# Reordering the start-up phase: weight loads split over two DMA queues, and the scale, bias and high/low-half preparation interleaved across the engines

A Trainium2 kernel in raw Bass, reviewed for correctness before it was run.

## The reference

~~~python
import numpy as np
import jax
import jax.numpy as jnp
def _softmax(x, axis=-1):
    return jax.nn.softmax(x, axis=axis)
def _gelu(x):
    return jax.nn.gelu(x, approximate=True)
def _silu(x):
    return jax.nn.silu(x)
def _sigmoid(x):
    return jax.nn.sigmoid(x)
def _layernorm(x, axis=-1, eps=1e-05):
    m = jnp.mean(x, axis=axis, keepdims=True)
    v = jnp.var(x, axis=axis, keepdims=True)
    return (x - m) / jnp.sqrt(v + eps)
def _scatter_add(tgt, idx, src, axis=0):
    return tgt.at[idx].add(src)
def _segment_sum(src, seg, n):
    return jax.ops.segment_sum(src, seg, n)
kernel_name = 'mk_cond_resid_d1_seqx_r2_bba3f0'
def setup_inputs(seed: int=0):
    np.random.seed(seed)
    _w = jnp.asarray
    def _rec_inputs():
        import jax
        import jax.numpy as jnp
        _rk = jax.random.key(seed)
        x = -0.000125 + 0.9999 * jax.random.normal(jax.random.fold_in(_rk, 1), (16, 512, 512), jnp.float32)
        _lenS = 512 - jax.random.randint(jax.random.fold_in(_rk, 7), (16,), 0, max(1, 512 // 4) + 1, jnp.int32)
        _lenS2 = 512 - jax.random.randint(jax.random.fold_in(_rk, 8), (16,), 0, max(1, 512 // 4) + 1, jnp.int32)
        cond_1024 = -0.00493535 + 1.00056 * jax.random.normal(jax.random.fold_in(_rk, 11), (16, 512), jnp.float32)
        return (x, cond_1024)
    x, cond_1024 = _rec_inputs()
    def _L0_cond_setup():
        import jax, jax.numpy as jnp
        import numpy as np
        import math
        N, T, D, H = (64, 256, 512, 512)
        key = jax.random.key(seed)
        k1, k2, k3, k4 = jax.random.split(key, 4)
        x = jax.random.normal(k1, (N, T, D), dtype=jnp.float32)
        h0 = jax.random.normal(k2, (N, H), dtype=jnp.float32)
        Wx = jax.random.normal(k3, (D, 4 * H), dtype=jnp.float32) / math.sqrt(D)
        Wh = jax.random.normal(k4, (H, 4 * H), dtype=jnp.float32) / math.sqrt(H)
        b = jnp.zeros((4 * H,), dtype=jnp.float32)
        return {'x': x, 'h0': h0, 'Wx': Wx, 'Wh': Wh, 'b': b}
    _L0_cond_all = _L0_cond_setup()
    _L0_cond_in = {k: v for k, v in _L0_cond_all.items() if k in ('Wx', 'Wh', 'b')}
    del _L0_cond_all
    return {'x': x, 'cond_1024': cond_1024, 'L0_cond_Wx': _L0_cond_in['Wx'], 'L0_cond_Wh': _L0_cond_in['Wh'], 'L0_cond_b': _L0_cond_in['b']}
def reference(x, cond_1024, L0_cond_Wx, L0_cond_Wh, L0_cond_b):
    import jax
    import jax.numpy as jnp
    def _L0_cond_ref(x, h0, Wx, Wh, b):
        import jax, jax.numpy as jnp
        import numpy as np
        import math
        N, T, D, H = (64, 256, 512, 512)
        Hdim = h0.shape[1]
        xW = jnp.einsum('ntd,dg->ntg', x, Wx) + b
        def step(carry, xw_t):
            prev_h, prev_c = carry
            a = xw_t + prev_h @ Wh
            i = jax.nn.sigmoid(a[:, :Hdim])
            f = jax.nn.sigmoid(a[:, Hdim:2 * Hdim])
            o = jax.nn.sigmoid(a[:, 2 * Hdim:3 * Hdim])
            g = jnp.tanh(a[:, 3 * Hdim:])
            next_c = f * prev_c + i * g
            next_h = o * jnp.tanh(next_c)
            return ((next_h, next_c), next_h)
        c0 = jnp.zeros_like(h0)
        _, hs = jax.lax.scan(step, (h0, c0), jnp.swapaxes(xW, 0, 1))
        return jnp.swapaxes(hs, 0, 1)
    x = x + _L0_cond_ref(x, cond_1024, L0_cond_Wx, L0_cond_Wh, L0_cond_b)
    return x
_drawn_inputs = setup_inputs
def setup_inputs(seed=0):
    import zlib
    import numpy as np
    out = dict(_drawn_inputs(seed))
    spreads = {'L0_cond_b': (0.0, 0.1)}
    factors = {}
    for name, (base, spread) in spreads.items():
        noise = np.random.default_rng([zlib.crc32(name.encode()), seed]).standard_normal(out[name].shape)
        drawn = base * np.exp(spread * noise) if base else spread * noise
        out[name] = jnp.asarray(drawn.astype(out[name].dtype))
    for name, factor in factors.items():
        out[name] = (out[name] * factor).astype(out[name].dtype)
    return out
~~~

## The kernel before

This version passed the check below.

~~~python
from contextlib import ExitStack
import concourse.bass as bass
from concourse import mybir
ALU = mybir.AluOpType
ACT = mybir.ActivationFunctionType
AX = mybir.AxisListType
F32 = mybir.dt.float32
F16 = mybir.dt.float16
I32 = mybir.dt.int32
TINY = 2.0 ** -60
G, Q, C, B = 4, 4, 4, 16
NG = 2
CHUNK = 16
QUARTER = 4
QUARTERS = CHUNK // QUARTER
GATE_ORDER = (3, 1, 0, 2)
def lstm_kernel(nc, x, h0, wx, wh, bias, out):
    P, T = out.shape[0], out.shape[1]
    F = C * B
    CHUNKS = T // CHUNK
    HALF = CHUNK // 2
    GL = 256
    assert P == 128 and T % CHUNK == 0 and CHUNKS >= 2 and x.shape[1] == T
    with ExitStack() as ctx:
        def sb(name, shape, dt):
            return ctx.enter_context(nc.sbuf_tensor(name, shape, dt))
        def psum(name, shape, dt):
            return ctx.enter_context(nc.psum_tensor(name, shape, dt))
        def sem(name):
            return ctx.enter_context(nc.semaphore(name))
        w32 = {k: sb(f"{k}32", [128, C, NG * Q, GL], F32) for k in ("wx", "wh")}
        w_high = {k: sb(f"{k}_high", [128, C, NG * Q, GL], F16) for k in ("wx", "wh")}
        w_low = {k: sb(f"{k}_low", [128, C, NG * Q, GL], F16) for k in ("wx", "wh")}
        b_rows = sb("b_rows", [128, NG, GL], F32)
        h0_feat = sb("h0_feat", [128, C, B], F32)
        ones = sb("ones", [128, 128], F32)
        w_tops = sb("w_tops", [128, 2, C], F32)
        tops = sb("tops", [128, 3], F32)
        bounds = sb("bounds", [128, 3], F32)
        exponents = sb("exponents", [128, 3], I32)
        scale_bits = sb("scale_bits", [128, 3], I32)
        inverse_bits = sb("inverse_bits", [128, 3], I32)
        wx_scale, wh_scale, h0_scale = (scale_bits[:, n:n + 1].bitcast(F32) for n in range(3))
        wx_inverse, wh_inverse = (inverse_bits[:, n:n + 1].bitcast(F32) for n in range(2))
        half_scale = sb("half_scale", [128, 2], F32)
        top_scale = sb("top_scale", [128, 1], F32)
        h0_cap = sb("h0_cap", [128, 1], F32)
        factors = sb("factors", [128, 4], F32)
        x_tops = sb("x_tops", [128, 4], F32)
        x_top = sb("x_top", [128, 1], F32)
        x_bound = sb("x_bound", [128, 1], F32)
        x_exponent = sb("x_exponent", [128, 1], I32)
        x_scale_bits = sb("x_scale_bits", [128, 1], I32)
        acc_scale = sb("acc_scale", [128, 1], F32)
        scales = [sb(f"scales{i}", [128, 4], F32) for i in range(2)]
        inverses = [sb(f"inverses{i}", [128, 4], I32) for i in range(2)]
        x_ring = [sb(f"x_ring{i}", [128, CHUNK, F], F32) for i in range(2)]
        x_halves = sb("x_halves", [128, CHUNK, C, 2, B], F16)
        out_ring = [sb(f"out_ring{i}", [128, HALF, F], F32) for i in range(2)]
        h_halves = [sb(f"h_halves{i}", [128, C, 3, B], F16) for i in range(2)]
        h_feat = [sb(f"h_feat{i}", [128, C, B], F32) for i in range(2)]
        turned = [sb(f"turned{n}", [128, 8, 2, B], F32) for n in range(NG)]
        preact = [sb(f"preact{n}", [128, 8, B], F32) for n in range(NG)]
        gates = [[sb(f"gates{p}{n}", [128, 5, 2 * B], F32) for n in range(NG)] for p in range(2)]
        products = [sb(f"products{n}", [128, 2, 2 * B], F32) for n in range(NG)]
        o_gate = [sb(f"o_gate{n}", [128, 2 * B], F32) for n in range(NG)]
        cell_tanh = [sb(f"cell_tanh{n}", [128, 2 * B], F32) for n in range(NG)]
        acc = [[psum(f"acc{p}{n}", [128, 512], F32) for n in range(NG)] for p in range(2)]
        sums = psum("sums", [128, 512], F32)
        w_loaded = {k: [sem(f"{k}_loaded{c}") for c in range(C)] for k in ("wx", "wh")}
        b_loaded = sem("b_loaded")
        h0_loaded = sem("h0_loaded")
        x_loaded = [sem(f"x_loaded{i}") for i in range(2)]
        out_free = [sem(f"out_free{i}") for i in range(2)]
        ones_ready = sem("ones_ready")
        zeroed = sem("zeroed")
        dve_setup = sem("dve_setup")
        tops_ready = sem("tops_ready")
        sums_ready = sem("sums_ready")
        wx_scale_ready = sem("wx_scale_ready")
        wh_scale_ready = sem("wh_scale_ready")
        wx_high_done = sem("wx_high_done")
        wh_high_done = sem("wh_high_done")
        wx_low_done = sem("wx_low_done")
        wh_low_done = sem("wh_low_done")
        b_ready = sem("b_ready")
        x_tops_done = sem("x_tops_done")
        x_top_ready = sem("x_top_ready")
        x_sum_ready = sem("x_sum_ready")
        x_scale_ready = sem("x_scale_ready")
        scale_step = sem("scale_step")
        x_high_ready = sem("x_high_ready")
        x_ready = sem("x_ready")
        acc_opened = sem("acc_opened")
        bias_placed = sem("bias_placed")
        acc_ready = sem("acc_ready")
        turned_ready = sem("turned_ready")
        preact_ready = sem("preact_ready")
        gates_ready = sem("gates_ready")
        products_ready = sem("products_ready")
        cell_ready = sem("cell_ready")
        cell_tanh_ready = sem("cell_tanh_ready")
        h_high_ready = sem("h_high_ready")
        h_feat_ready = sem("h_feat_ready")
        h_ready = sem("h_ready")
        out_ready = sem("out_ready")
        block = ctx.enter_context(nc.Block())
        @block.sync
        def _(sp):
            sp.dma_start(x_ring[0][:], x[:, 0:CHUNK, :]).then_inc(x_loaded[0], 16)
            for c in range(C):
                sp.dma_start(w32["wx"][:, c], wx[:, c]).then_inc(w_loaded["wx"][c], 16)
            sp.dma_start(x_ring[1][:], x[:, CHUNK:2 * CHUNK, :]).then_inc(x_loaded[1], 16)
            for chunk in range(CHUNKS):
                for half in range(2):
                    first = chunk * CHUNK + half * HALF
                    sp.wait_ge(out_ready, first + HALF)
                    sp.dma_start(out[:, first:first + HALF, :], out_ring[half][:]).then_inc(out_free[half], 16)
                if chunk + 2 < CHUNKS:
                    first = (chunk + 2) * CHUNK
                    sp.dma_start(x_ring[chunk % 2][:], x[:, first:first + CHUNK, :]).then_inc(x_loaded[chunk % 2], 16)
            for half in range(2):
                sp.wait_ge(out_free[half], 16 * CHUNKS + 1)
        @block.gpsimd
        def _(pool):
            pool.memset(ones[:], 1.0).then_inc(ones_ready, 1)
            for p in range(2):
                pool.memset(h_halves[p][:], 0.0).then_inc(zeroed, 1)
                for n in range(NG):
                    pool.memset(gates[p][n][:], 0.0).then_inc(zeroed, 1)
            for half in range(2):
                pool.memset(out_ring[half][:], 0.0).then_inc(out_free[half], 1)
        @block.scalar
        def _(act):
            act.dma_start(b_rows[:], bias).then_inc(b_loaded, 16)
            act.dma_start(h0_feat[:], h0).then_inc(h0_loaded, 16)
            for c in range(C):
                act.dma_start(w32["wh"][:, c], wh[:, c]).then_inc(w_loaded["wh"][c], 16)
            def high_of_w(k, n, c, done):
                act.activation(w_high[k][:, c, :, 0:64], w32[k][:, c, :, 0:64], ACT.Copy, scale=scale_bits[:, n:n + 1].bitcast(F32))
                act.activation(w_high[k][:, c, :, 64:GL], w32[k][:, c, :, 64:GL], ACT.Copy, scale=half_scale[:, n:n + 1])\
                    .then_inc(done, 1)
            act.wait_ge(wx_scale_ready, 1)
            for c in range(C):
                high_of_w("wx", 0, c, wx_high_done)
            act.wait_ge(wh_scale_ready, 1)
            for c in range(C):
                high_of_w("wh", 1, c, wh_high_done)
            def high_of_x(chunk, q):
                steps = slice(QUARTER * q, QUARTER * q + QUARTER)
                act.activation(x_halves[:, steps, :, 0, :], x_ring[chunk % 2][:, steps, :].rearrange("p t (c b) -> p t c b", b=B),
                               ACT.Copy, scale=scales[chunk % 2][:, 0:1]).then_inc(x_high_ready, 1)
            rescale = [act.alloc_register(f"rescale{p}") for p in range(2)]
            b_scale = [act.alloc_register(f"b_scale{p}") for p in range(2)]
            act.wait_ge(x_loaded[0], 16)
            act.wait_ge(x_scale_ready, 1)
            high_of_x(0, 0)
            high_of_x(0, 1)
            act.reg_load(rescale[0], inverses[0][0:1, 3:4])
            act.reg_load(b_scale[0], scales[0][0:1, 3:4].bitcast(I32))
            def place_bias(t):
                for n in range(NG):
                    act.activation(acc[t % 2][n][:, 0:GL], b_rows[:, n], ACT.Copy, scale=b_scale[t // CHUNK % 2])\
                        .then_inc(bias_placed, 1)
            act.wait_ge(b_ready, 1)
            act.wait_ge(acc_opened, 2 * NG)
            place_bias(0)
            for t in range(T):
                par = t % 2
                chunk, at = divmod(t, CHUNK)
                if t + 1 < T:
                    place_bias(t + 1)
                for n in range(NG):
                    act.wait_ge(preact_ready, NG * t + n + 1)
                    act.activation(gates[par][n][:, 1:5, :], preact[n][:].rearrange("p (g c) b -> p g (c b)", g=G), ACT.Tanh,
                                   scale=rescale[chunk % 2]).then_inc(gates_ready, 1)
                for n in range(NG):
                    act.wait_ge(cell_ready, NG * t + n + 1)
                    act.activation(cell_tanh[n][:], gates[1 - par][n][:, 0, :], ACT.Tanh, scale=0.5)\
                        .then_inc(cell_tanh_ready, 1)
                if at in (0, 1):
                    high_of_x(chunk, at + 2)
                if at in (13, 14) and chunk + 1 < CHUNKS:
                    if at == 13:
                        act.wait_ge(x_loaded[(chunk + 1) % 2], 16 * ((chunk + 1) // 2 + 1))
                        act.wait_ge(x_scale_ready, chunk + 2)
                    high_of_x(chunk + 1, at - 13)
                    if at == 14:
                        act.reg_load(rescale[(chunk + 1) % 2], inverses[(chunk + 1) % 2][0:1, 3:4])
                        act.reg_load(b_scale[(chunk + 1) % 2], scales[(chunk + 1) % 2][0:1, 3:4].bitcast(I32))
        @block.tensor
        def _(pe):
            pe.wait_ge(ones_ready, 1)
            pe.wait_ge(x_top_ready, 1)
            pe.matmul(sums[:, 8:9], ones[:], x_top[:], start=True, stop=True).then_inc(x_sum_ready, 1)
            pe.wait_ge(tops_ready, 1)
            pe.matmul(sums[:, 0:1], ones[:], tops[:, 0:1], start=True, stop=True).then_inc(sums_ready, 1)
            pe.wait_ge(tops_ready, 2)
            pe.matmul(sums[:, 1:3], ones[:], tops[:, 1:3], start=True, stop=True).then_inc(sums_ready, 1)
            def input_part(slot, par, n):
                for c in range(C):
                    for w in (w_high["wx"], w_low["wx"]):
                        for j in range(Q):
                            pe.matmul(acc[par][n][32 * j:32 * j + 32, 0:GL], x_halves[:, slot, c], w[:, c, n * Q + j],
                                      start=False, stop=False, skip_group_check=True)
            def recurrent_low(par, n, of):
                for c in of:
                    for j in range(Q):
                        pe.matmul(acc[par][n][32 * j:32 * j + 32, 0:GL], h_halves[1 - par][:, c, 0:2], w_low["wh"][:, c, n * Q + j],
                                  start=False, stop=False, skip_group_check=True)
            def recurrent_high(par, n, of):
                for c in of:
                    for j in range(Q):
                        last = pe.matmul(acc[par][n][32 * j:32 * j + 32, 0:GL], h_halves[1 - par][:, c, 1:3], w_high["wh"][:, c, n * Q + j],
                                         start=False, stop=c == C - 1, skip_group_check=True)
                return last
            pe.wait_ge(wx_low_done, C)
            pe.wait_ge(zeroed, 6)
            for p in range(2):
                for n in range(NG):
                    for j in range(Q):
                        opened = pe.matmul(acc[p][n][32 * j:32 * j + 32, 0:GL], h_halves[0][:, 0, 0:2], w_high["wx"][:, 0, j],
                                           start=True, stop=False, skip_group_check=True)
                    opened.then_inc(acc_opened, 1)
            pe.wait_ge(x_ready, 1)
            for n in range(NG):
                pe.wait_ge(bias_placed, n + 1)
                input_part(0, 0, n)
            pe.wait_ge(wh_low_done, C)
            for t in range(T):
                par = t % 2
                chunk, at = divmod(t, CHUNK)
                pe.wait_ge(h_high_ready, NG * t + 1)
                recurrent_low(par, 0, (0, 1))
                recurrent_low(par, 1, (0, 1))
                pe.wait_ge(h_ready, NG * t + 1)
                recurrent_high(par, 0, (0, 1))
                pe.wait_ge(h_high_ready, NG * t + 2)
                recurrent_low(par, 0, (2, 3))
                pe.wait_ge(h_ready, NG * t + 2)
                recurrent_high(par, 0, (2, 3)).then_inc(acc_ready, 1)
                recurrent_high(par, 1, (0, 1))
                recurrent_low(par, 1, (2, 3))
                recurrent_high(par, 1, (2, 3)).then_inc(acc_ready, 1)
                if at == 9 and chunk + 1 < CHUNKS:
                    pe.wait_ge(x_top_ready, chunk + 2)
                    pe.matmul(sums[:, 8:9], ones[:], x_top[:], start=True, stop=True).then_inc(x_sum_ready, 1)
                if t + 1 < T:
                    if (t + 1) % QUARTER == 0:
                        pe.wait_ge(x_ready, (t + 1) // QUARTER + 1)
                    for n in range(NG):
                        pe.wait_ge(bias_placed, NG * (t + 1) + n + 1)
                        input_part((t + 1) % CHUNK, 1 - par, n)
        @block.vector
        def _(dve):
            count = [0]
            def then(ins):
                count[0] += 1
                ins.then_inc(dve_setup, 1)
                dve.wait_ge(dve_setup, count[0])
            def search_w(k, n, c):
                dve.wait_ge(w_loaded[k][c], 16)
                dve.tensor_reduce(w_tops[:, n, c:c + 1], w32[k][:, c], AX.XY, ALU.max, apply_absolute_value=True)\
                    .then_inc(dve_setup, 1)
                count[0] += 1
            def scale_of(a, b):
                then(dve.tensor_scalar(bounds[:, a:b], sums[:, a:b], TINY, None, ALU.max))
                then(dve.tensor_scalar(exponents[:, a:b], bounds[:, a:b].bitcast(I32), 0x7F800000, None, ALU.bitwise_and))
                dve.tensor_scalar(scale_bits[:, a:b], exponents[:, a:b], -1.0, float((127 + 14 + 127) << 23), ALU.mult, ALU.add)
                then(dve.tensor_scalar(inverse_bits[:, a:b], exponents[:, a:b], float(-(14 << 23)), None, ALU.add))
            def low_of_w(k, n, c, high_done, done):
                dve.wait_ge(high_done, c + 1)
                dve.scalar_tensor_tensor(w_low[k][:, c, :, 0:64], w32[k][:, c, :, 0:64], scale_bits[:, n:n + 1].bitcast(F32),
                                         w_high[k][:, c, :, 0:64], ALU.mult, ALU.subtract)
                dve.scalar_tensor_tensor(w_low[k][:, c, :, 64:GL], w32[k][:, c, :, 64:GL], half_scale[:, n:n + 1],
                                         w_high[k][:, c, :, 64:GL], ALU.mult, ALU.subtract).then_inc(done, 1)
            dve.wait_ge(x_loaded[0], 16)
            dve.tensor_reduce(x_top[:], x_ring[0][:], AX.XY, ALU.max, apply_absolute_value=True).then_inc(x_top_ready, 1)
            dve.wait_ge(zeroed, 6)
            dve.wait_ge(b_loaded, 16)
            dve.tensor_scalar(b_rows[:, :, 64:GL], b_rows[:, :, 64:GL], 0.5, None, ALU.mult).then_inc(b_ready, 1)
            dve.wait_ge(h0_loaded, 16)
            then(dve.tensor_reduce(tops[:, 2:3], h0_feat[:], AX.XY, ALU.max, apply_absolute_value=True))
            for c in range(C):
                search_w("wx", 0, c)
            dve.wait_ge(dve_setup, count[0])
            dve.tensor_reduce(tops[:, 0:1], w_tops[:, 0], AX.X, ALU.max).then_inc(tops_ready, 1)
            search_w("wh", 1, 0)
            dve.wait_ge(sums_ready, 1)
            scale_of(0, 1)
            dve.tensor_scalar(half_scale[:, 0:1], wx_scale, 0.5, None, ALU.mult).then_inc(wx_scale_ready, 1)
            dve.wait_ge(wx_scale_ready, 1)
            for c in range(1, C):
                search_w("wh", 1, c)
                low_of_w("wx", 0, c - 1, wx_high_done, wx_low_done)
            dve.wait_ge(dve_setup, count[0])
            dve.tensor_reduce(tops[:, 1:2], w_tops[:, 1], AX.X, ALU.max).then_inc(tops_ready, 1)
            low_of_w("wx", 0, C - 1, wx_high_done, wx_low_done)
            dve.wait_ge(sums_ready, 2)
            scale_of(1, 3)
            dve.tensor_scalar(half_scale[:, 1:2], wh_scale, 0.5, None, ALU.mult).then_inc(wh_scale_ready, 1)
            dve.tensor_scalar(top_scale[:], wh_scale, 2.0 ** 13, None, ALU.mult)
            dve.tensor_scalar(h0_cap[:], wh_scale, h0_scale, None, ALU.mult)
            dve.tensor_copy(factors[:, 0:1], wx_inverse)
            dve.tensor_scalar(factors[:, 1:2], wh_inverse, 0.5, None, ALU.mult)
            dve.tensor_copy(factors[:, 2:3], wh_inverse)
            then(dve.memset(factors[:, 3:4], 1.0))
            def x_bound_of():
                dve.tensor_scalar(x_bound[:], sums[:, 8:9], TINY, None, ALU.max).then_inc(scale_step, 1)
            def x_exponent_of():
                dve.tensor_scalar(x_exponent[:], x_bound[:].bitcast(I32), 0x7F800000, None, ALU.bitwise_and).then_inc(scale_step, 1)
            def x_scale_of():
                dve.tensor_scalar(x_scale_bits[:], x_exponent[:], -1.0, float((127 + 14 + 127) << 23), ALU.mult, ALU.add)\
                    .then_inc(scale_step, 1)
            def acc_scale_of():
                dve.tensor_scalar(acc_scale[:], x_scale_bits[:].bitcast(F32), wx_scale, top_scale[:], ALU.mult, ALU.min)\
                    .then_inc(scale_step, 1)
            def scales_of(par):
                dve.tensor_scalar(scales[par][:], factors[:], acc_scale[:], None, ALU.mult).then_inc(scale_step, 1)
            def inverses_of(par):
                dve.tensor_scalar(inverses[par][:], scales[par][:].bitcast(I32), -1.0, float(254 << 23), ALU.mult, ALU.add)\
                    .then_inc(x_scale_ready, 1)
            dve.wait_ge(x_sum_ready, 1)
            x_bound_of()
            dve.wait_ge(scale_step, 1)
            x_exponent_of()
            dve.wait_ge(scale_step, 2)
            x_scale_of()
            dve.wait_ge(scale_step, 3)
            acc_scale_of()
            dve.wait_ge(scale_step, 4)
            then(dve.tensor_scalar(acc_scale[:], acc_scale[:], h0_cap[:], None, ALU.min))
            scales_of(0)
            dve.wait_ge(scale_step, 5)
            inverses_of(0)
            dve.wait_ge(x_scale_ready, 1)
            dve.tensor_scalar(h_halves[1][:, :, 1, :], h0_feat[:], scales[0][:, 2:3], None, ALU.mult).then_inc(h_high_ready, NG)
            dve.wait_ge(h_high_ready, NG)
            dve.scalar_tensor_tensor(h_halves[1][:, :, 2, :], h0_feat[:], scales[0][:, 2:3], h_halves[1][:, :, 1, :],
                                     ALU.mult, ALU.subtract).then_inc(h_ready, NG)
            def low_of_x(chunk, q):
                steps = slice(QUARTER * q, QUARTER * q + QUARTER)
                halves = x_halves[:, steps].rearrange("p t c s b -> p (t c) s b")
                dve.wait_ge(x_high_ready, QUARTERS * chunk + q + 1)
                dve.scalar_tensor_tensor(halves[:, :, 1, :], x_ring[chunk % 2][:, steps, :].rearrange("p t (c b) -> p (t c) b", b=B),
                                         scales[chunk % 2][:, 0:1], halves[:, :, 0, :], ALU.mult, ALU.subtract).then_inc(x_ready, 1)
            low_of_x(0, 0)
            low_of_x(0, 1)
            for c in range(C):
                low_of_w("wh", 1, c, wh_high_done, wh_low_done)
            for t in range(T):
                par = t % 2
                chunk, at = divmod(t, CHUNK)
                later = (chunk + 1) % 2
                following = (t + 1) // CHUNK % 2
                nth = [NG * t + n + 1 for n in range(NG)]
                def turn(n):
                    dve.wait_ge(acc_ready, nth[n])
                    dve.transpose(turned[n][:].rearrange("p g s b -> p (g s b)"), acc[par][n][:, 0:GL]).then_inc(turned_ready, 1)
                def add_halves(n):
                    dve.wait_ge(turned_ready, nth[n])
                    dve.tensor_tensor(preact[n][:], turned[n][:, :, 0, :], turned[n][:, :, 1, :], ALU.add).then_inc(preact_ready, 1)
                def gate_products(n):
                    dve.wait_ge(gates_ready, nth[n])
                    dve.scalar_tensor_tensor(products[n][:], gates[par][n][:, 2:4, :], 1.0, gates[par][n][:, 0:2, :],
                                             ALU.add, ALU.mult).then_inc(products_ready, 1)
                def output_gate(n):
                    dve.tensor_scalar(o_gate[n][:], gates[par][n][:, 4, :], 1.0, scales[following][:, 1:2], ALU.add, ALU.mult)
                def new_cell(n):
                    dve.wait_ge(products_ready, nth[n])
                    dve.scalar_tensor_tensor(gates[1 - par][n][:, 0, :], products[n][:, 0, :], 0.5, products[n][:, 1, :],
                                             ALU.mult, ALU.add).then_inc(cell_ready, 1)
                def high_of_h(n):
                    og, ct = (k[n][:].rearrange("p (c b) -> p c b", b=B) for k in (o_gate, cell_tanh))
                    dve.wait_ge(cell_tanh_ready, nth[n])
                    dve.tensor_tensor(h_halves[par][:, 2 * n:2 * n + 2, 1, :], og, ct, ALU.mult).then_inc(h_high_ready, 1)
                def full_h(n):
                    og, ct = (k[n][:].rearrange("p (c b) -> p c b", b=B) for k in (o_gate, cell_tanh))
                    dve.tensor_tensor(h_feat[par][:, 2 * n:2 * n + 2, :], og, ct, ALU.mult).then_inc(h_feat_ready, 1)
                def low_of_h(n):
                    cs = slice(2 * n, 2 * n + 2)
                    dve.wait_ge(h_feat_ready, nth[n])
                    dve.tensor_tensor(h_halves[par][:, cs, 2, :], h_feat[par][:, cs, :], h_halves[par][:, cs, 1, :], ALU.subtract)\
                        .then_inc(h_ready, 1)
                turn(0)
                add_halves(0)
                turn(1)
                add_halves(1)
                gate_products(0)
                output_gate(0)
                new_cell(0)
                gate_products(1)
                output_gate(1)
                high_of_h(0)
                new_cell(1)
                full_h(0)
                low_of_h(0)
                high_of_h(1)
                full_h(1)
                low_of_h(1)
                half, slot = divmod(at, HALF)
                if slot == 0:
                    dve.wait_ge(out_free[half], 16 * chunk + 1)
                dve.scalar_tensor_tensor(out_ring[half][:, slot, :], h_feat[par][:].rearrange("p c b -> p (c b)"),
                                         inverses[following][:, 2:3].bitcast(F32), x_ring[chunk % 2][:, at, :],
                                         ALU.mult, ALU.add).then_inc(out_ready, 1)
                if at in (1, 2):
                    low_of_x(chunk, at + 1)
                if chunk + 1 == CHUNKS:
                    continue
                if at in (3, 4, 5, 6):
                    if at == 3:
                        dve.wait_ge(x_loaded[later], 16 * ((chunk + 1) // 2 + 1))
                    q = at - 3
                    dve.tensor_reduce(x_tops[:, q:q + 1], x_ring[later][:, QUARTER * q:QUARTER * q + QUARTER, :], AX.XY, ALU.max,
                                      apply_absolute_value=True).then_inc(x_tops_done, 1)
                elif at == 8:
                    dve.wait_ge(x_tops_done, QUARTERS * (chunk + 1))
                    dve.tensor_reduce(x_top[:], x_tops[:], AX.X, ALU.max).then_inc(x_top_ready, 1)
                elif at == 10:
                    dve.wait_ge(x_sum_ready, chunk + 2)
                    x_bound_of()
                elif at == 11:
                    dve.wait_ge(scale_step, 5 * chunk + 6)
                    x_exponent_of()
                    dve.wait_ge(scale_step, 5 * chunk + 7)
                    x_scale_of()
                elif at == 12:
                    dve.wait_ge(scale_step, 5 * chunk + 8)
                    acc_scale_of()
                    dve.wait_ge(scale_step, 5 * chunk + 9)
                    scales_of(later)
                elif at == 13:
                    dve.wait_ge(scale_step, 5 * chunk + 10)
                    inverses_of(later)
                elif at in (14, 15):
                    low_of_x(chunk + 1, at - 14)
def kernel(**inputs):
    import numpy as np
    from concourse import bacc
    from concourse.bass_utils import run_bass_kernel_spmd
    nc = bacc.Bacc("TRN2", target_bir_lowering=False, num_devices=1)
    x = np.asarray(inputs["x"])
    T = x.shape[1]
    def features_first(a):
        return a.reshape(B, -1, Q, C, 32).transpose(2, 4, 1, 3, 0).reshape(128, -1, C * B)
    def weight_tiles(w):
        w = w.reshape(Q, C, 32, G, Q, NG, 2, 32)[:, :, :, GATE_ORDER]
        return w.transpose(0, 2, 1, 5, 4, 3, 6, 7).reshape(128, C, NG * Q, 256)
    def bias_rows(b):
        rows = np.zeros((Q, 2, B, NG, 256), b.dtype)
        rows[:, 0] = b.reshape(G, Q, NG, 2, 32)[list(GATE_ORDER)].transpose(1, 2, 0, 3, 4).reshape(Q, 1, NG, 256)
        return rows.reshape(128, NG, 256)
    laid = {
        "x": features_first(x),
        "h0": features_first(np.asarray(inputs["cond_1024"])[:, None]).reshape(128, C, B),
        "wx": weight_tiles(np.asarray(inputs["L0_cond_Wx"])),
        "wh": weight_tiles(np.asarray(inputs["L0_cond_Wh"])),
        "b": bias_rows(np.asarray(inputs["L0_cond_b"])),
    }
    arrays, args = {}, []
    for name, a in laid.items():
        a = np.ascontiguousarray(a)
        arrays[f"in_{name}"] = a
        args.append(nc.dram_tensor(f"in_{name}", a.shape, mybir.dt.from_np(a.dtype), kind="ExternalInput").ap())
    args.append(nc.dram_tensor("out_0", (128, T, C * B), F32, kind="ExternalOutput").ap())
    lstm_kernel(nc, *args)
    r = run_bass_kernel_spmd(nc, [arrays], core_ids=[0])
    y = np.asarray(r.results[0]["out_0"])
    return np.ascontiguousarray(y.reshape(Q, 32, T, C, B).transpose(4, 2, 0, 3, 1).reshape(B, T, Q * C * 32))
~~~

## The change

The change shortens the time before the first LSTM step. Each weight chunk is loaded in two halves, one issued from the sync queue and one from the scalar queue, with the `wx` chunks first. The Vector engine searches `wx` and then `wh` as the chunks land, and works out the first x scale while the Scalar engine forms the high halves of `wx`. The preparation of bias and h0 moves later, and the first x quarters are interleaved with the high and low halves of `wh`.

~~~diff
--- before.py
+++ after.py
@@ -106,11 +106,13 @@
         out_ready = sem("out_ready")
         block = ctx.enter_context(nc.Block())
         @block.sync
         def _(sp):
+            for c in range(C):
+                sp.dma_start(w32["wx"][:, c, 0:Q], wx[:, c, 0:Q]).then_inc(w_loaded["wx"][c], 16)
             sp.dma_start(x_ring[0][:], x[:, 0:CHUNK, :]).then_inc(x_loaded[0], 16)
             for c in range(C):
-                sp.dma_start(w32["wx"][:, c], wx[:, c]).then_inc(w_loaded["wx"][c], 16)
+                sp.dma_start(w32["wh"][:, c, 0:Q], wh[:, c, 0:Q]).then_inc(w_loaded["wh"][c], 16)
             sp.dma_start(x_ring[1][:], x[:, CHUNK:2 * CHUNK, :]).then_inc(x_loaded[1], 16)
             for chunk in range(CHUNKS):
                 for half in range(2):
                     first = chunk * CHUNK + half * HALF
@@ -131,32 +133,36 @@
             for half in range(2):
                 pool.memset(out_ring[half][:], 0.0).then_inc(out_free[half], 1)
         @block.scalar
         def _(act):
+            for c in range(C):
+                act.dma_start(w32["wx"][:, c, Q:], wx[:, c, Q:]).then_inc(w_loaded["wx"][c], 16)
+            act.dma_start(h0_feat[:], h0).then_inc(h0_loaded, 16)
+            for c in range(C):
+                act.dma_start(w32["wh"][:, c, Q:], wh[:, c, Q:]).then_inc(w_loaded["wh"][c], 16)
             act.dma_start(b_rows[:], bias).then_inc(b_loaded, 16)
-            act.dma_start(h0_feat[:], h0).then_inc(h0_loaded, 16)
-            for c in range(C):
-                act.dma_start(w32["wh"][:, c], wh[:, c]).then_inc(w_loaded["wh"][c], 16)
             def high_of_w(k, n, c, done):
                 act.activation(w_high[k][:, c, :, 0:64], w32[k][:, c, :, 0:64], ACT.Copy, scale=scale_bits[:, n:n + 1].bitcast(F32))
                 act.activation(w_high[k][:, c, :, 64:GL], w32[k][:, c, :, 64:GL], ACT.Copy, scale=half_scale[:, n:n + 1])\
                     .then_inc(done, 1)
             act.wait_ge(wx_scale_ready, 1)
             for c in range(C):
                 high_of_w("wx", 0, c, wx_high_done)
-            act.wait_ge(wh_scale_ready, 1)
-            for c in range(C):
-                high_of_w("wh", 1, c, wh_high_done)
             def high_of_x(chunk, q):
                 steps = slice(QUARTER * q, QUARTER * q + QUARTER)
                 act.activation(x_halves[:, steps, :, 0, :], x_ring[chunk % 2][:, steps, :].rearrange("p t (c b) -> p t c b", b=B),
                                ACT.Copy, scale=scales[chunk % 2][:, 0:1]).then_inc(x_high_ready, 1)
             rescale = [act.alloc_register(f"rescale{p}") for p in range(2)]
             b_scale = [act.alloc_register(f"b_scale{p}") for p in range(2)]
+            act.wait_ge(wh_scale_ready, 1)
+            high_of_w("wh", 1, 0, wh_high_done)
             act.wait_ge(x_loaded[0], 16)
             act.wait_ge(x_scale_ready, 1)
             high_of_x(0, 0)
+            high_of_w("wh", 1, 1, wh_high_done)
             high_of_x(0, 1)
+            high_of_w("wh", 1, 2, wh_high_done)
+            high_of_w("wh", 1, 3, wh_high_done)
             act.reg_load(rescale[0], inverses[0][0:1, 3:4])
             act.reg_load(b_scale[0], scales[0][0:1, 3:4].bitcast(I32))
             def place_bias(t):
                 for n in range(NG):
@@ -258,9 +264,9 @@
                 count[0] += 1
                 ins.then_inc(dve_setup, 1)
                 dve.wait_ge(dve_setup, count[0])
             def search_w(k, n, c):
-                dve.wait_ge(w_loaded[k][c], 16)
+                dve.wait_ge(w_loaded[k][c], 32)
                 dve.tensor_reduce(w_tops[:, n, c:c + 1], w32[k][:, c], AX.XY, ALU.max, apply_absolute_value=True)\
                     .then_inc(dve_setup, 1)
                 count[0] += 1
             def scale_of(a, b):
@@ -273,39 +279,24 @@
                 dve.scalar_tensor_tensor(w_low[k][:, c, :, 0:64], w32[k][:, c, :, 0:64], scale_bits[:, n:n + 1].bitcast(F32),
                                          w_high[k][:, c, :, 0:64], ALU.mult, ALU.subtract)
                 dve.scalar_tensor_tensor(w_low[k][:, c, :, 64:GL], w32[k][:, c, :, 64:GL], half_scale[:, n:n + 1],
                                          w_high[k][:, c, :, 64:GL], ALU.mult, ALU.subtract).then_inc(done, 1)
-            dve.wait_ge(x_loaded[0], 16)
-            dve.tensor_reduce(x_top[:], x_ring[0][:], AX.XY, ALU.max, apply_absolute_value=True).then_inc(x_top_ready, 1)
-            dve.wait_ge(zeroed, 6)
-            dve.wait_ge(b_loaded, 16)
-            dve.tensor_scalar(b_rows[:, :, 64:GL], b_rows[:, :, 64:GL], 0.5, None, ALU.mult).then_inc(b_ready, 1)
-            dve.wait_ge(h0_loaded, 16)
-            then(dve.tensor_reduce(tops[:, 2:3], h0_feat[:], AX.XY, ALU.max, apply_absolute_value=True))
             for c in range(C):
                 search_w("wx", 0, c)
             dve.wait_ge(dve_setup, count[0])
             dve.tensor_reduce(tops[:, 0:1], w_tops[:, 0], AX.X, ALU.max).then_inc(tops_ready, 1)
-            search_w("wh", 1, 0)
+            dve.wait_ge(x_loaded[0], 16)
+            dve.tensor_reduce(x_top[:], x_ring[0][:], AX.XY, ALU.max, apply_absolute_value=True).then_inc(x_top_ready, 1)
             dve.wait_ge(sums_ready, 1)
             scale_of(0, 1)
             dve.tensor_scalar(half_scale[:, 0:1], wx_scale, 0.5, None, ALU.mult).then_inc(wx_scale_ready, 1)
+            dve.wait_ge(h0_loaded, 16)
+            then(dve.tensor_reduce(tops[:, 2:3], h0_feat[:], AX.XY, ALU.max, apply_absolute_value=True))
             dve.wait_ge(wx_scale_ready, 1)
-            for c in range(1, C):
+            for c in range(C):
                 search_w("wh", 1, c)
-                low_of_w("wx", 0, c - 1, wx_high_done, wx_low_done)
             dve.wait_ge(dve_setup, count[0])
             dve.tensor_reduce(tops[:, 1:2], w_tops[:, 1], AX.X, ALU.max).then_inc(tops_ready, 1)
-            low_of_w("wx", 0, C - 1, wx_high_done, wx_low_done)
-            dve.wait_ge(sums_ready, 2)
-            scale_of(1, 3)
-            dve.tensor_scalar(half_scale[:, 1:2], wh_scale, 0.5, None, ALU.mult).then_inc(wh_scale_ready, 1)
-            dve.tensor_scalar(top_scale[:], wh_scale, 2.0 ** 13, None, ALU.mult)
-            dve.tensor_scalar(h0_cap[:], wh_scale, h0_scale, None, ALU.mult)
-            dve.tensor_copy(factors[:, 0:1], wx_inverse)
-            dve.tensor_scalar(factors[:, 1:2], wh_inverse, 0.5, None, ALU.mult)
-            dve.tensor_copy(factors[:, 2:3], wh_inverse)
-            then(dve.memset(factors[:, 3:4], 1.0))
             def x_bound_of():
                 dve.tensor_scalar(x_bound[:], sums[:, 8:9], TINY, None, ALU.max).then_inc(scale_step, 1)
             def x_exponent_of():
                 dve.tensor_scalar(x_exponent[:], x_bound[:].bitcast(I32), 0x7F800000, None, ALU.bitwise_and).then_inc(scale_step, 1)
@@ -325,30 +316,46 @@
             dve.wait_ge(scale_step, 1)
             x_exponent_of()
             dve.wait_ge(scale_step, 2)
             x_scale_of()
+            low_of_w("wx", 0, 0, wx_high_done, wx_low_done)
+            dve.wait_ge(sums_ready, 2)
+            scale_of(1, 3)
+            dve.tensor_scalar(half_scale[:, 1:2], wh_scale, 0.5, None, ALU.mult).then_inc(wh_scale_ready, 1)
+            low_of_w("wx", 0, 1, wx_high_done, wx_low_done)
+            dve.tensor_scalar(top_scale[:], wh_scale, 2.0 ** 13, None, ALU.mult)
+            dve.tensor_scalar(h0_cap[:], wh_scale, h0_scale, None, ALU.mult)
+            dve.tensor_copy(factors[:, 0:1], wx_inverse)
+            dve.tensor_scalar(factors[:, 1:2], wh_inverse, 0.5, None, ALU.mult)
+            dve.tensor_copy(factors[:, 2:3], wh_inverse)
+            then(dve.memset(factors[:, 3:4], 1.0))
             dve.wait_ge(scale_step, 3)
             acc_scale_of()
             dve.wait_ge(scale_step, 4)
             then(dve.tensor_scalar(acc_scale[:], acc_scale[:], h0_cap[:], None, ALU.min))
             scales_of(0)
             dve.wait_ge(scale_step, 5)
             inverses_of(0)
+            low_of_w("wx", 0, 2, wx_high_done, wx_low_done)
+            low_of_w("wx", 0, 3, wx_high_done, wx_low_done)
+            dve.wait_ge(zeroed, 6)
             dve.wait_ge(x_scale_ready, 1)
             dve.tensor_scalar(h_halves[1][:, :, 1, :], h0_feat[:], scales[0][:, 2:3], None, ALU.mult).then_inc(h_high_ready, NG)
             dve.wait_ge(h_high_ready, NG)
             dve.scalar_tensor_tensor(h_halves[1][:, :, 2, :], h0_feat[:], scales[0][:, 2:3], h_halves[1][:, :, 1, :],
                                      ALU.mult, ALU.subtract).then_inc(h_ready, NG)
+            dve.wait_ge(b_loaded, 16)
+            dve.tensor_scalar(b_rows[:, :, 64:GL], b_rows[:, :, 64:GL], 0.5, None, ALU.mult).then_inc(b_ready, 1)
             def low_of_x(chunk, q):
                 steps = slice(QUARTER * q, QUARTER * q + QUARTER)
                 halves = x_halves[:, steps].rearrange("p t c s b -> p (t c) s b")
                 dve.wait_ge(x_high_ready, QUARTERS * chunk + q + 1)
                 dve.scalar_tensor_tensor(halves[:, :, 1, :], x_ring[chunk % 2][:, steps, :].rearrange("p t (c b) -> p (t c) b", b=B),
                                          scales[chunk % 2][:, 0:1], halves[:, :, 0, :], ALU.mult, ALU.subtract).then_inc(x_ready, 1)
-            low_of_x(0, 0)
-            low_of_x(0, 1)
             for c in range(C):
                 low_of_w("wh", 1, c, wh_high_done, wh_low_done)
+                if c < 2:
+                    low_of_x(0, c)
             for t in range(T):
                 par = t % 2
                 chunk, at = divmod(t, CHUNK)
                 later = (chunk + 1) % 2
~~~

## The check

The check is the build for the chip, then a run in the instruction-level simulator with its race detector on. The run must end, and the outputs must be finite and agree with the reference within bounds. The ways it can end:

A. it passes
B. a data race: two accesses to the same memory (SBUF, PSUM or DRAM) that nothing orders, a PSUM bank conflict among them
C. a semaphore race: a wait that different increments can meet, or an increment or clear that is not ordered with a wait and can change what the wait sees
D. deadlock or hang: instructions wait on each other for ever, whether the build finds the cycle, the simulator stops, or the run times out
E. NaN or inf turns up in an output or on the way
F. wrong values: finite, but they differ from the reference by more than the check allows
G. a read of memory that was never written or still holds another tile's data, or an access out of bounds
H. the build refuses the kernel: no space, an operand or instruction that the hardware rules do not allow, or a check of the builder such as low-precision accumulation
I. the chip stops the program with an error

## The review, before the run

**DMA counts.** Each `w_loaded[k][c]` now receives 16 from `sp` and 16 from `act`. The only wait is `dve.wait_ge(w_loaded[k][c], 32)`, the full total, so one half cannot satisfy it. `0:Q` and `Q:` together cover all eight tiles. ACT reads `w32` only after `wx_scale_ready` or `wh_scale_ready`, which DVE raises after its searches. Safe.

**Deadlock.**
- DVE raises `tops_ready`=1, then `x_top_ready`=1. PE waits for them in the other order, which is harmless.
- ACT finishes all four `wx` highs without needing DVE again, so DVE's `wx_high_done` waits of 1 to 4 are met.
- `wh_scale_ready` needs `sums_ready`=2, which needs `tops_ready`=2, already raised by then.
- ACT order is wh0, x0, wh1, x1, wh2, wh3. DVE consumes lows in the order wh0, x0, wh1, x1, wh2, wh3.
- PE waits for `wx_low_done`=4, `zeroed`=6, `x_ready`=1 and `wh_low_done`=4, all reached.
- `b_ready` precedes the `wh` lows, and ACT waits for it only after its highs.

No cycle.

**Moved SBUF work.**
- `dve.wait_ge(zeroed, 6)` still precedes the writes to `h_halves[1]`.
- `b_rows` is halved after `b_loaded` 16 and before `b_ready`.
- `tops[:, 2:3]` is waited through `then` before the second `tops_ready`.
- `factors`, `top_scale` and `h0_cap` are closed by `then(dve.memset(factors[:, 3:4], 1.0))` before `acc_scale_of`.
- DVE now writes `scale_bits[:, 1:3]` and `half_scale[:, 1:2]` while ACT may still read column 0. The bytes are disjoint. The old loop already interleaves `h_halves` slots between PE and DVE in this way.

**Numerics.** The formulas and operands are the same, and `scale_step` still counts 1 to 5. No change in values is expected.

**PSUM accumulators.** The four `acc` banks keep their old ordering through `acc_opened`, `bias_placed`, `acc_ready` and `preact_ready`.

**PSUM bank `sums`: least trust.** All three setup matmuls write this one 2 KiB bank, in columns 8, 0 and 1:3, over all 128 partitions. Before the change, `x_bound_of()` came after `dve.wait_ge(sums_ready, 2)`, so PE had finished with the bank when DVE read column 8.

The new DVE order is:
1. `dve.tensor_reduce(tops[:, 1:2], ...).then_inc(tops_ready, 1)` raises `tops_ready` to 2.
2. `dve.wait_ge(x_sum_ready, 1)` is satisfied by PE's first matmul, long finished.
3. `x_bound_of()` reads `sums[:, 8:9]`.
4. Two more scale steps and `low_of_w("wx", 0, 0, ...)` run.
5. Only now comes `dve.wait_ge(sums_ready, 2)`.

On PE, `pe.wait_ge(tops_ready, 2)` releases `pe.matmul(sums[:, 1:3], ...)` as soon as step 1 completes. Steps 2 and 3 need nothing from that matmul, and the matmul needs nothing from step 3. The PE write and the DVE read of the same bank and quadrants are therefore unordered. They are also released at the same moment, so they are likely to overlap in time.

The columns are disjoint, but that does not help. The Trainium skill's PSUM page says a TensorE write and a VectorE read in one bank and quadrant collide even at different columns, and that guarding must be by bank.

The other reads of `sums` are ordered. `scale_of(0, 1)` is closed by `then` before `tops_ready` reaches 2. `scale_of(1, 3)` follows `sums_ready`=2. In the time loop, the matmul at `at == 9` is followed by the read at `at == 10` under `x_sum_ready`.

Moving `dve.wait_ge(sums_ready, 2)` ahead of `x_bound_of()`, or giving column 8 its own bank, would close the gap. The remaining doubt is whether the detector works by bank or only by bytes.

Chances: A 25%, B 66%, C 3%, D 2%, E 1%, F 1%, G 1%, H 1%, I 0%.

Forecast: B

## The result

The version failed with a data race.

~~~text
PsumBankConflict: PSUM bank conflict (core 0): PE WRITE(sums) and the earlier DVE READ(sums) both use PSUM bank 4, partitions 0-31, and nothing orders them: the earlier instruction is DVE instruction #18 and engine PE is only synchronized with DVE instructions through #17. Two engines may not access one 2048-byte PSUM bank within the same 32-partition quadrant at the same time, reads included and whether or not their bytes overlap (here partitions 0-127 on DVE and 0-127 on PE): the bank is one single-ported RAM per partition and the hardware does not arbitrate. On trn2 the NEFF runs to completion and NRT reports TRAINIUM_NC_ERROR_TYPE_PSUM_COLLISION (NRT_EXEC_COMPLETED_WITH_ERR, code 1004), a colliding read can return corrupted data and a colliding Activation or DVE write is mostly dropped; measured for every pairing of a PE write, an Activation read or write and a DVE read or write in one block, clean across quadrants and across banks. Order the two with a semaphore wait, or put them on different banks. (neuron-cc's scheduler fences such pairs, in a pass concourse does not run; Tile serializes the accesses to each PSUM bank.)
Prior Instruction I-74505 : DVE TensorScalarPtr wait:S[x_sum_ready]>=1 out=[dt.float32@x_bound_set:[[1, 128], [1, 1]]] in=[dt.float32@sums_set+8:[[512, 128], [1, 1]], 0.0000000000000000008673617379884035] op0=AluOpType.max reverse0=False op1=AluOpType.bypass reverse1=False apply_transpose=False is_tensor_scalar_addr=False is_scalar_tensor_tensor=False is_tensor_tensor_scan=False negate_second_output=False  update:S[scale_step]++1
Current Instruction I-5649 :  PE Matmult wait:S[tops_ready]>=2 out=[dt.float32@sums_set+1:[[512, 128], [1, 2]]] in=[dt.float32@tops_set+1:[[3, 128], [1, 2]], dt.float32@ones_set:[[128, 128], [1, 128]]] start_tensor_calc=True stop_tensor_calc=True tile_size=(128, 128) tile_position=(0, 0)  update:S[sums_ready]++1
~~~

## The repair

A later version passed the same check. Against the failing version:

~~~diff
--- before.py
+++ after.py
@@ -66,7 +66,9 @@
         o_gate = [sb(f"o_gate{n}", [128, 2 * B], F32) for n in range(NG)]
         cell_tanh = [sb(f"cell_tanh{n}", [128, 2 * B], F32) for n in range(NG)]
         acc = [[psum(f"acc{p}{n}", [128, 512], F32) for n in range(NG)] for p in range(2)]
-        sums = psum("sums", [128, 512], F32)
+        wx_sums = psum("wx_sums", [128, 512], F32)
+        wh_sums = psum("wh_sums", [128, 512], F32)
+        x_sums = psum("x_sums", [128, 512], F32)
         w_loaded = {k: [sem(f"{k}_loaded{c}") for c in range(C)] for k in ("wx", "wh")}
         b_loaded = sem("b_loaded")
         h0_loaded = sem("h0_loaded")
@@ -198,11 +200,11 @@
         def _(pe):
             pe.wait_ge(ones_ready, 1)
             pe.wait_ge(x_top_ready, 1)
-            pe.matmul(sums[:, 8:9], ones[:], x_top[:], start=True, stop=True).then_inc(x_sum_ready, 1)
+            pe.matmul(x_sums[:, 0:1], ones[:], x_top[:], start=True, stop=True).then_inc(x_sum_ready, 1)
             pe.wait_ge(tops_ready, 1)
-            pe.matmul(sums[:, 0:1], ones[:], tops[:, 0:1], start=True, stop=True).then_inc(sums_ready, 1)
+            pe.matmul(wx_sums[:, 0:1], ones[:], tops[:, 0:1], start=True, stop=True).then_inc(sums_ready, 1)
             pe.wait_ge(tops_ready, 2)
-            pe.matmul(sums[:, 1:3], ones[:], tops[:, 1:3], start=True, stop=True).then_inc(sums_ready, 1)
+            pe.matmul(wh_sums[:, 1:3], ones[:], tops[:, 1:3], start=True, stop=True).then_inc(sums_ready, 1)
             def input_part(slot, par, n):
                 for c in range(C):
                     for w in (w_high["wx"], w_low["wx"]):
@@ -250,7 +252,7 @@
                 recurrent_high(par, 1, (2, 3)).then_inc(acc_ready, 1)
                 if at == 9 and chunk + 1 < CHUNKS:
                     pe.wait_ge(x_top_ready, chunk + 2)
-                    pe.matmul(sums[:, 8:9], ones[:], x_top[:], start=True, stop=True).then_inc(x_sum_ready, 1)
+                    pe.matmul(x_sums[:, 0:1], ones[:], x_top[:], start=True, stop=True).then_inc(x_sum_ready, 1)
                 if t + 1 < T:
                     if (t + 1) % QUARTER == 0:
                         pe.wait_ge(x_ready, (t + 1) // QUARTER + 1)
@@ -269,7 +271,7 @@
                 dve.tensor_reduce(w_tops[:, n, c:c + 1], w32[k][:, c], AX.XY, ALU.max, apply_absolute_value=True)\
                     .then_inc(dve_setup, 1)
                 count[0] += 1
-            def scale_of(a, b):
+            def scale_of(sums, a, b):
                 then(dve.tensor_scalar(bounds[:, a:b], sums[:, a:b], TINY, None, ALU.max))
                 then(dve.tensor_scalar(exponents[:, a:b], bounds[:, a:b].bitcast(I32), 0x7F800000, None, ALU.bitwise_and))
                 dve.tensor_scalar(scale_bits[:, a:b], exponents[:, a:b], -1.0, float((127 + 14 + 127) << 23), ALU.mult, ALU.add)
@@ -287,7 +289,7 @@
             dve.wait_ge(x_loaded[0], 16)
             dve.tensor_reduce(x_top[:], x_ring[0][:], AX.XY, ALU.max, apply_absolute_value=True).then_inc(x_top_ready, 1)
             dve.wait_ge(sums_ready, 1)
-            scale_of(0, 1)
+            scale_of(wx_sums, 0, 1)
             dve.tensor_scalar(half_scale[:, 0:1], wx_scale, 0.5, None, ALU.mult).then_inc(wx_scale_ready, 1)
             dve.wait_ge(h0_loaded, 16)
             then(dve.tensor_reduce(tops[:, 2:3], h0_feat[:], AX.XY, ALU.max, apply_absolute_value=True))
@@ -297,7 +299,7 @@
             dve.wait_ge(dve_setup, count[0])
             dve.tensor_reduce(tops[:, 1:2], w_tops[:, 1], AX.X, ALU.max).then_inc(tops_ready, 1)
             def x_bound_of():
-                dve.tensor_scalar(x_bound[:], sums[:, 8:9], TINY, None, ALU.max).then_inc(scale_step, 1)
+                dve.tensor_scalar(x_bound[:], x_sums[:, 0:1], TINY, None, ALU.max).then_inc(scale_step, 1)
             def x_exponent_of():
                 dve.tensor_scalar(x_exponent[:], x_bound[:].bitcast(I32), 0x7F800000, None, ALU.bitwise_and).then_inc(scale_step, 1)
             def x_scale_of():
@@ -319,7 +321,7 @@
             x_scale_of()
             low_of_w("wx", 0, 0, wx_high_done, wx_low_done)
             dve.wait_ge(sums_ready, 2)
-            scale_of(1, 3)
+            scale_of(wh_sums, 1, 3)
             dve.tensor_scalar(half_scale[:, 1:2], wh_scale, 0.5, None, ALU.mult).then_inc(wh_scale_ready, 1)
             low_of_w("wx", 0, 1, wx_high_done, wx_low_done)
             dve.tensor_scalar(top_scale[:], wh_scale, 2.0 ** 13, None, ALU.mult)
~~~

## Why

The three setup matmuls all write one PSUM tensor, `sums`, declared as `[128, 512]` F32. That is one 2048-byte bank on 128 partitions, and the tool names it bank 4. The x sum is in column 8, the `wx` sum in column 0, and the `wh` and h0 sums in columns 1:3.

Before the change, DVE ran `dve.wait_ge(sums_ready, 2)` and `scale_of(1, 3)` before `x_bound_of()`. The last setup matmul had then completed before DVE read column 8. The change moved that wait behind `x_bound_of()`, two more scale steps and `low_of_w("wx", 0, 0, ...)`. No other line took over the ordering.

The DVE instructions, leaving out waits and counting from 1, show what the message means:
- 1 to 4 are the `wx` searches, 5 the reduce into `tops[:, 0:1]`, and 6 the reduce into `x_top`.
- 7 to 10 are `scale_of(0, 1)`, 11 is `half_scale[:, 0:1]`, and 12 is the h0 reduce.
- 13 to 16 are the `wh` searches.
- 17 is the reduce into `tops[:, 1:2]`, which raises `tops_ready` to 2.
- 18 is `x_bound_of()`, which reads `sums[:, 8:9]`.

PE's last setup matmul, `pe.matmul(sums[:, 1:3], ...)`, is released by `pe.wait_ge(tops_ready, 2)`, and no wait of PE up to there reaches a later DVE instruction than the one that raises it. PE therefore knows of DVE through #17, as the tool says, and not of #18. In the other direction, DVE's wait before #18 is `x_sum_ready` at 1, which PE's first matmul raised. That says nothing of the last one. The read and the write share bank and partitions, and nothing orders them.

In the repair, `x_sums` and `wh_sums` remove the conflict. `x_bound_of()` now reads `x_sums[:, 0:1]`, while the matmul released by `tops_ready` at 2 writes `wh_sums[:, 1:3]`. This is a cure, because the two accesses no longer meet in a bank, and the early x scale is kept. The four `acc` banks and these three make seven of eight, and the repaired version passed.

The change of `scale_of` to take the tensor, and the new column index for x, are bookkeeping for the split. A separate `wx_sums` is not needed for this message. Its matmul is followed by `dve.wait_ge(sums_ready, 1)`, and its read (#7) comes before `tops_ready` reaches 2. Keeping `wx` in the bank of x, in a column of its own, so two banks in all for the sums, should also do; not run. Moving `dve.wait_ge(sums_ready, 2)` ahead of `x_bound_of()` should also order the pair without a cycle, since that matmul needs nothing that DVE does after raising `tops_ready` to 2; not run.

The split weight loads, the wait for 32, the moved bias and h0 work and the interleaved `wh` halves are unchanged in the repair. They have no part in the failure.

The report shows a missing order. It does not show that the two accesses overlapped in time.

## On a chip

It could do harm on a chip whenever the matmul and the read overlap. By the Trainium skill's PSUM page, a TensorE write and a VectorE read in one bank and quadrant raise `PSUM_COLLISION` (status 1004) even at disjoint columns, and the read can return wrong data, here the bound from which the first x scale is made. No run on a chip is shown, so how often the two would overlap here is open.

## The review in hindsight

The review was right in letter, place and cause. The deciding step compared what releases each side: "Steps 2 and 3 need nothing from that matmul, and the matmul needs nothing from step 3." It made that comparison by bank and not by column, and it noticed that the old position of `dve.wait_ge(sums_ready, 2)` had been giving the order. The tool names the same pair, with `tops_ready` as PE's wait and `x_sum_ready` as DVE's.

It left 25% for a pass on the doubt that the detector might go by bytes. The tool's text settles that: it objects "whether or not their bytes overlap".

One remark goes beyond the evidence. The review says the two accesses "are likely to overlap in time", but on their timing the report records only that nothing orders them, with the DVE read as the earlier instruction. The forecast did not depend on it.

## What to carry to other kernels

When a wait is moved later in an engine's stream, list every access that now stands in front of it and ask what else orders each one; a wait placed for one value may also have been guarding another. For PSUM, make that list by bank and 32-partition quadrant, not by column, and include reads. Small results that are produced and consumed on different schedules can go in separate banks when banks are free, as the repair did here with seven of eight.
